# A change to a kernel

A Trainium2 kernel in raw Bass for eight cores. Each change is traced through the code before it is run; then its result is given, and at the end why.

## The inputs

From the reference program:

~~~python
kernel_name = 'mk_decoder_preln_d1_seqx_r4_006ba0'
~~~

The reference program's inputs, by name, type and shape, before any split over the cores:

~~~text
x: float32 [32, 128, 512]
ctx_512: float32 [32, 128, 128]
L0_attn_W_in: float32 [512, 1536]
L0_attn_b_in: float32 [1536]
L0_attn_W_out: float32 [512, 512]
L0_attn_b_out: float32 [512]
L0_attn_gamma: float32 [512]
L0_attn_beta: float32 [512]
L0_ffn_W_r: float32 [8, 512]
L0_ffn_b_r: float32 [8]
L0_ffn_W1: float32 [2048, 512]
L0_ffn_b1: float32 [2048]
L0_ffn_W2: float32 [512, 2048]
L0_ffn_b2: float32 [512]
L0_ffn_A1: float32 [8, 8, 512]
L0_ffn_B1: float32 [8, 2048, 8]
L0_ffn_A2: float32 [8, 8, 2048]
L0_ffn_B2: float32 [8, 512, 8]
~~~

## The kernel

This version passes the check below. Parts that the changes do not touch are left out, as marked.

~~~python
from contextlib import ExitStack
import numpy as np
import concourse.bass as bass
from concourse import mybir
F32 = mybir.dt.float32
F16 = mybir.dt.float16
ALU = mybir.AluOpType
ACT = mybir.ActivationFunctionType
AX = mybir.AxisListType
NCORES = 8
P = 128
BATCH, S, D = 32, 128, 512
ROWS = BATCH // NCORES
GB = 2
NG = ROWS // GB
T = GB * S
KC = D // P
F = 2048
FC = F // P
NH, KVH, DH = 32, 8, 16
HPG = NH // KVH
PAIRS = NH // 2
SLOT = 64
NE, R = 8, 8
ER = NE * R
U1W = ER + NE
ROT = D // 2
EPS = 1e-5
SCORE_SCALE = DH ** -0.5
IDENTITY_WEIGHT = 0.5
LORA_SCALE = 2.0
HUGE = 3.0e38
SX = 2.0 ** 6
SW = 2.0 ** 10
# ... lines 35 to 41 left out
N_COLS = sum(COLS.values())
class Signal:
    def __init__(self, sem, per_group, by=1):
        self.sem, self.per_group, self.by = sem, per_group, by
    def count(self, g, k=None):
        k = self.per_group if k is None else k
        return g * (self.per_group * self.by) + k * self.by
class Chain:
    def __init__(self, eng, sig):
        self.eng, self.sig, self.g, self.n = eng, sig, 0, 0
    def begin(self, g):
        self.g, self.n = g, 0
# ... lines 54 to 56 left out
    def link(self, instruction):
        self.step(instruction)
        self.eng.wait_ge(self.sig.sem, self.sig.count(self.g, self.n))
    def end(self):
        assert self.n == self.sig.per_group, (self.sig.sem, self.n)
def build(nc, x_d, keys_d, ctx_d, kconst_d, w_in_d, cols_d, b_kv_d, w_out_d, b_out_d,
          a1r_d, b_r_d, w1t_d, w2t_d, b2_d, b1t_d, a2t_d, b2t_d, rope_d, kd_d, out_d):
    ctx = ExitStack()
    with ctx:
        def sb(name, shape, dt=F32):
            return ctx.enter_context(nc.sbuf_tensor(name, shape, dt))
        def sem(name):
            return ctx.enter_context(nc.semaphore(name))
        def sig(name, per_group, by=1):
            return Signal(sem(name), per_group, by)
# ... lines 72 to 76 left out
        w1 = sb("w1", [P, 2, KC, F], F16)
        a1r = sb("a1r", [P, KC, 2, U1W], F16)
        a2 = sb("a2", [P, FC, 2, ER], F16)
        lb1h = sb("lb1h", [P, F], F16)
        lb1l = sb("lb1l", [P, F], F16)
        lb2h = sb("lb2h", [P, D], F16)
        lb2l = sb("lb2l", [P, D], F16)
        cols = sb("cols", [P, N_COLS])
        edges = np.cumsum([0, *COLS.values()])
        gamma, beta, bq, b1c = (cols[:, int(a):int(b)] for a, b in zip(edges[:-1], edges[1:]))
        bias_rows = sb("bias_rows", [P, 3 * D], F16)
# ... lines 88 to 95 left out
        small = sb("small", [P, 4, GB])
# ... lines 97 to 101 left out
        X = sb("X", [P, NG, GB, D])
        stat = sb("stat", [P, NG, GB, 6])
        mv = sb("mv", [P, NG, 3, GB, 2])
        nrm = sb("nrm", [P, NG, 11, GB])
        XN = sb("XN", [P, GB, D])
        OUT = sb("OUT", [P, GB, D])
        H1, H2 = (OUT[:, i, :].rearrange("p (s t) -> p s t", s=2) for i in range(2))
        xn1 = [XN, OUT]
# ... lines 110 to 116 left out
        KV = [KV0, part_b(2, 2).rearrange("p (b h n) -> p b h n", b=GB, h=2)]
        ffn_scratch = sb("ffn_scratch", [P, 1536])
        bias_stage = ffn_scratch
# ... lines 120 to 169 left out
        u2, us, z2f, z2g = (T2[:, i // 2, (i % 2) * GB * ER:(i % 2 + 1) * GB * ER].rearrange("p (b e) -> p b e", b=GB)
                            for i in range(4))
        z2s = sin[:, 0:GB * ER].bitcast(F16).rearrange("p (b h e) -> p b h e", b=GB, h=2)
# ... lines 173 to 178 left out
        stages += [(0, 0, KC * U1W), (0, KC * U1W, D), (0, KC * U1W + D, FC * ER)]
        stages += [(i, 0, 2048) for i in range(KC)]
        banks = [ctx.enter_context(nc.psum_tensor(f"bank{i}", [P, 512], F32)) for i in range(8)]
        FB, UB, AB = banks[0:2], banks[2], banks[3:8]
# ... lines 183 to 185 left out
        TURN_B = [[FB[0], FB[1]], [FB[0], FB[1]]]
        KV_B = [[[AB[3], AB[4]], [UB, AB[0]]], [[FB[0], FB[1]], [UB, AB[0]]]]
        Q_B = [[AB[1], AB[2]], [FB[0], FB[1]]]
        A_B = [AB[3], UB]
# ... lines 190 to 195 stand in the diff
        s_w_out = sem("w_out_loaded")
        s_rows = sem("row_constants_loaded")
        s_const = sem("constants_made")
        s_stage = [sem(f"stage{i}_loaded") for i in range(len(stages))]
# ... lines 200 to 207 left out
        x_in = [sem(f"x{g}_loaded") for g in range(NG)]
# ... lines 209 to 211 left out
        norm1 = sig("norm1_ready", 1)
# ... lines 213 to 215 left out
        xnT_ps = sig("xnT_in_psum", GB)
        xg_rdy = sig("xnT_with_gamma_and_beta", GB)
# ... lines 218 to 264 left out
        rho_rdy = sig("rho_ready", 2 * GB)
        zz_rdy = sig("z_parts_ready", 1)
        zT_ps = sig("zT_in_psum", 1)
        zT_rdy = sig("zT_ready", 1)
# ... lines 269 to 275 stand in the diff
        dve_x = sig("vector_step_x", 29 - GB)
        pool_n1 = sig("pool_step_norm1", NORM_STEPS)
        pool_l1 = sig("pool_step_l1", 2 * GB)
        pool_x = sig("pool_step_x", 2 * GB)
# ... lines 280 to 300 left out
        w1_v = w1t_d.rearrange("(k p) n -> p k n", p=P)
        w2_v = w2t_d.rearrange("(c p) n -> p c n", p=P)
        pieces = []
        for k in range(KC):
# ... lines 305 to 324 stand in the diff
            v = places[place][0:rows, first:first + int(np.prod(shape))]
            return v.rearrange("p (a n) -> p a n", a=shape[0]) if len(shape) == 2 else v
        def stage_count(i):
            return 16 * sum(len(pieces[j][0]) for j in range(i + 1) if slot_of[j] == slot_of[i])
        def split_before(i):
            place, first, n = stages[slot_of[i]]
            return max((j + 1 for j in range(i) for q, f, m in [stages[slot_of[j]]]
                        if q == place and f < first + n and first < f + m), default=0)
        def wait_split(eng, n):
            eng.wait_ge(s_lo, n)
        block = ctx.enter_context(nc.Block())
        @block.sync
        def _(sp):
            def load_piece(i):
                if i >= BEFORE_W2:
                    sp.wait_ge(x1_rdy.sem, x1_rdy.count(NG - 1))
                if split_before(i):
                    wait_split(sp, split_before(i))
                for (r0, r1), src in pieces[i][0]:
                    sp.dma_start(staged(i)[r0:r1], src).then_inc(s_stage[slot_of[i]], 16)
            def spread_keys(g):
                for a in range(2):
                    for i, part in enumerate((0, 0, 1)):
                        at = a * SLOT + i * DH
                        sp.dma_start(kx[at:at + DH, :, :, a, :],
                                     kd_d[part, g * GB:(g + 1) * GB].rearrange("b (g d) t -> d b g t", d=DH)).then_inc(kx_in.sem, 16)
            def store_max(g, b):
                sp.wait_ge(mT_rdy.sem, mT_rdy.count(g, b + 1))
                for a in range(2):
# ... lines 354 to 375 stand in the diff
            sp.dma_start(kd_d.rearrange("a b n t -> n a b t"), khl[:, :, :, :]).then_inc(s_kd, 16)
            sp.dma_start(vst[:, :, :], ctx_d[0:GB].rearrange("b t n -> t b n")).then_inc(v_in.sem, 16)
            sp.wait_ge(s_const, N_CONST)
            for a in range(2):
                at = a * SLOT + 3 * DH
# ... lines 381 to 391 stand in the diff
            spread_keys(1)
            for i in range(BEFORE_W2, n_pieces):
                load_piece(i)
            for b in range(GB):
                store_max(1, b)
            for g in range(NG):
                for b in range(GB):
                    sp.wait_ge(out_rdy.sem, out_rdy.count(g, b + 1))
                    sp.dma_start(out_d[g * GB + b], OUT[:, b, :]).then_inc(out_st.sem, 16)
# ... lines 401 to 406 stand in the diff
            pool.memset(idb[:, :], 0.0).then_inc(s_pconst, 1)
            pool.wait_ge(s_pconst, N_PCONST - 2)
            for m in (idf, idb):
# ... lines 410 to 412 left out
            n1, l1, xc = Chain(pool, pool_n1), Chain(pool, pool_l1), Chain(pool, pool_x)
            def rsqrt(chain, dst, src, scratch):
                n = src.shape[-1]
                chain.link(pool.tensor_tensor(scratch, src, small[:, 0, 0:n], ALU.add))
                return pool.tensor_tensor(dst, scratch, small[:, 1, 0:n], ALU.pow)
            def norm_scales(g):
                n1.begin(g)
# ... lines 420 to 429 stand in the diff
                pool.tensor_tensor(n[:, 6, :], n[:, 0, :], ones[:, 0:GB], ALU.add).then_inc(base1.sem, 1)
                n1.end()
            def token_weights(g, b):
                w = wn[:, g, b:b + 1]
                pool.wait_ge(norms.sem, norms.count(g, 2 * (b + 1)))
                l1.link(pool.tensor_tensor(w, ss[:, g, b, 0:1], ss[:, g, b, 1:2], ALU.mult))
                l1.link(pool.tensor_tensor(w, w, small[:, 1, 0:1], ALU.pow))
                pool.tensor_tensor(w, w, small[:, 3, 0:1], ALU.mult).then_inc(wn_rdy.sem, 1)
            def query_norm(g, b):
                pool.wait_ge(stats2.sem, stats2.count(g, b + 1))
                rsqrt(xc, nrm[:, g, 8, b:b + 1], mv[:, g, 1, b, 1:2], nrm[:, g, 7, b:b + 1]).then_inc(norm2.sem, 1)
# ... lines 441 to 447 left out
            def ffn_norm(g, b):
                pool.wait_ge(stats3.sem, stats3.count(g, b + 1))
                rsqrt(xc, nrm[:, g, 9, b:b + 1], mv[:, g, 2, b, 1:2], nrm[:, g, 10, b:b + 1]).then_inc(norm3.sem, 1)
# ... lines 451 to 456 left out
            pool.wait_ge(s_const, N_CONST)
# ... lines 458 to 469 left out
            l1.end()
# ... lines 471 to 475 left out
            xc.end()
            xc.begin(1)
# ... lines 478 to 486 left out
            xc.end()
            for c in range(FC):
                low_weighted(1, c)
        @block.scalar
# ... lines 491 to 498 stand in the diff
            def scale_xn(g, b):
                act.wait_ge(xnT_ps.sem, xnT_ps.count(g, b + 1))
                for k in range(KC):
                    cs = slice(k * P, (k + 1) * P)
                    last = act.activation(xn1[g][:, b, cs], TURN_B[g][b][:, cs], ACT.Identity, scale=gamma[:, k:k + 1], bias=beta[:, k:k + 1])
                last.then_inc(xg_rdy.sem, 1)
            def make_base(g):
                act.wait_ge(base1.sem, base1.count(g))
                act.wait_ge(pool_n1.sem, pool_n1.count(g))
                for b in range(GB):
                    act.wait_ge(xn_rdy.sem, xn_rdy.count(g, b + 1))
                    act.activation(X[:, g, b, :], X[:, g, b, :], ACT.Identity, scale=nrm[:, g, 6, b:b + 1], bias=nrm[:, g, 5, b:b + 1]).then_inc(base_rdy.sem, 1)
            def high_xn(g, b):
                act.wait_ge(xg_rdy.sem, xg_rdy.count(g, b + 1))
                act.activation(xnT[g][:, 0, :, b * S:(b + 1) * S], xn1[g][:, b, :].rearrange("p (k t) -> p k t", k=KC), ACT.Copy, scale=SX).then_inc(xn_hi.sem, 1)
            def kv_norms(g, b):
                act.wait_ge(kv_ps.sem, kv_ps.count(g, b + 1))
                act.activation(KV[g][:, b, 1, ROT:], KV_B[g][b][0][:, ROT:], ACT.Copy).then_inc(k_kept.sem, 1)
                for o in range(2):
                    if o:
                        act.wait_ge(v_turned.sem, v_turned.count(g, b + 1))
                    act.activation(junk[g], KV_B[g][b][o][:, :], ACT.Square, scale=1.0 / (SX * SW), accum_out=ss[:, g, b, o:o + 1]).then_inc(norms.sem, 1)
                    act.wait_ge(norms.sem, norms.count(g, 2 * b + o + 1))
            def scale_q(g, b):
                act.wait_ge(a_rdy.sem, a_rdy.count(g, b + 1))
                act.wait_ge(q_ps.sem, q_ps.count(g, 2 if g else b + 1))
                for c in range(KC):
                    src = Q_B[g][c // 2][:, (c % 2) * T + b * S:(c % 2) * T + (b + 1) * S]
                    act.activation(QA[g][:, b, c, :], src, ACT.Identity,
                                   scale=acol[:, g, b, c:c + 1], bias=bqa[:, g, b, c:c + 1]).then_inc(qa_rdy.sem, 1)
            def high_keys():
                act.wait_ge(s_kc, 16)
                act.activation(khl[:, 0], keys[:, :, :], ACT.Copy, scale=SQ).then_inc(s_khi, 1)
# ... lines 532 to 536 left out
            def high_query(g, b):
                act.wait_ge(q2_rdy.sem, q2_rdy.count(g, b + 1))
                if g:
                    act.wait_ge(qxT_ps.sem, qxT_ps.count(0))
                    act.wait_ge(h3T_ps.sem, h3T_ps.count(0))
                act.activation(Qx[b].rearrange("p h (s e) -> p h s e", e=DH)[:, :, 0:3:2, :],
                               Q2[:, b, :].rearrange("p (h e) -> p h e", h=NH).unsqueeze(2).to_broadcast([P, NH, 2, DH]), ACT.Copy, scale=SQ).then_inc(qx_hi.sem, 1)
            def second_queries(g, b):
                act.wait_ge(qxT_ps.sem, qxT_ps.count(g, 2 * b + 2))
                src = AB[2][:, :].bitcast(F16).rearrange("p (q t) -> p q t", t=P)
                act.activation(QxT[g][b][:, PAIRS // 2:, :], src, ACT.Copy).then_inc(qxT_b.sem, 1)
            def exps(g, b, u):
# ... lines 549 to 553 left out
                act.activation(ex[n % RING], AB[1 + u % 2][:, :], ACT.Exp, scale=SCORE_SCALE / (SQ * SQ), bias=lnsa[:, :]).then_inc(ex_rdy.sem, 1)
            def high_exp(g, b, u):
# ... lines 556 to 559 left out
                act.activation(exh[n % RING], ex[n % RING], ACT.Copy).then_inc(ex_hi_a.sem, 1)
            def high_h3(g, b):
                act.wait_ge(h3T_ps.sem, h3T_ps.count(g, b + 1))
                act.activation(h3T[:, 0, :, b * S:(b + 1) * S], AB[b][:, :].rearrange("p (k t) -> p k t", k=KC), ACT.Copy, scale=SX).then_inc(h3_hi.sem, 1)
# ... lines 564 to 568 left out
            def gelu(g, c, out, product, done, read):
# ... lines 570 to 572 left out
                act.activation(out[:, c % 2, :], HB[g][c][:, 0:T], ACT.Gelu_apprx_tanh, bias=b1c[:, c:c + 1], scale=1.0 / (SX * SW)).then_inc(done.sem, 1)
            def high_hidden(g, c):
                act.wait_ge(t2_rdy.sem, t2_rdy.count(g, c + 1))
                if c >= 2:
                    act.wait_ge(u2_used.sem, u2_used.count(g, c - 1))
                act.activation(t2s[:, c % 2, 0, :], T2[:, c % 2, :], ACT.Copy).then_inc(t2_hi.sem, 1)
                act.wait_ge(hs_rdy.sem, hs_rdy.count(g, c + 1))
# ... lines 580 to 632 stand in the diff
            for c in range(FC + 2):
                if c < FC:
                    gelu(0, c, H1, f1_ps, h1_rdy, hs_rdy)
                if c < GB:
                    high_query(1, c)
# ... lines 638 to 641 left out
                if c in (3, 5):
                    second_queries(1, c // 2 - 1)
                if c in (2, 4):
                    high_values(1, c // 2 - 1)
                if c in W2_HIGH:
                    high_weights(BEFORE_W2 + W2_HIGH.index(c))
# ... lines 648 to 664 left out
        def _(dve):
            dve.memset(ones[:, :], 1.0).then_inc(s_const, 1)
            dve.memset(unit16[:, :], SU).then_inc(s_const, 1)
            dve.memset(vx[:, :, :, DH:DH + 1], SQ).then_inc(s_const, 1)
            dve.memset(lnsa[:, :], float(np.log(SA))).then_inc(s_const, 1)
            dve.memset(bias_rows[:, :], 0.0).then_inc(s_const, 1)
            dve.memset(kx[:, :, :, :, :], 0.0).then_inc(s_const, 1)
            dve.memset(Qx[0], 0.0).then_inc(s_const, 1)
            for e in range(NE):
                dve.memset(descend[:, e:e + 1], float(NE - e)).then_inc(s_const, 1)
            dve.wait_ge(s_cols, 16)
            dve.wait_ge(s_const, N_CONST)
            l1, xc, ff, turned = Chain(dve, dve_l1), Chain(dve, dve_x), Chain(dve, dve_ff), Chain(dve, dve_rot)
            def low_weights(i, part=0, parts=1):
                loads, shape, hi, lo, scale = pieces[i]
                rows, n = lo.shape[0], shape[0] // parts
                cs = slice(part * n, (part + 1) * n)
                dve.wait_ge(s_hi, i + 1)
                low = dve.scalar_tensor_tensor(lo[:, cs], staged(i, rows)[:, cs], scale, hi[0:rows, cs], ALU.mult, ALU.subtract)
                if part == parts - 1:
                    low.then_inc(s_lo, 1)
            def low_keys():
                dve.wait_ge(s_khi, 1)
                dve.scalar_tensor_tensor(khl[:, 1], keys[:, :, :], SQ, khl[:, 0], ALU.mult, ALU.subtract).then_inc(s_klo, 1)
# ... lines 689 to 695 stand in the diff
                    stats(st1, g, 0, b, stats1)
            def norm_x(g):
# ... lines 698 to 709 stand in the diff
                dve.wait_ge(kv_ps.sem, kv_ps.count(g, b + 1))
                by_cos, by_sin = rot[b][:, 0], rot[b][:, 1]
                def turn_half(h):
                    half = KV_B[g][b][h]
                    turned.step(dve.tensor_tensor(by_cos[:, h], half[:, 0:ROT], cos, ALU.mult))
                    for o in range(2):
                        turned.step(dve.tensor_tensor(by_sin[:, h, o::2], half[:, 1 - o:ROT:2], sin[:, o::2], ALU.mult))
                turn_half(1)
                dve.wait_ge(turned.sig.sem, turned.sig.count(g, turned.n))
                dve.memset(fence[:, 0:1], 0.0).then_inc(v_turned.sem, 1)
                dve.wait_ge(norms.sem, norms.count(g, 2 * b + 1))
                turn_half(0)
                dve.wait_ge(turned.sig.sem, turned.sig.count(g, turned.n))
                turned.step(dve.tensor_tensor(by_cos, by_cos, by_sin, ALU.add))
                dve.wait_ge(norms.sem, norms.count(g, 2 * b + 2))
                dve.tensor_tensor(KV[g][:, b, 0, ROT:], KV_B[g][b][1][:, ROT:], KV[g][:, b, 1, ROT:], ALU.mult).then_inc(kv_used.sem, 1)
                dve.wait_ge(turned.sig.sem, turned.sig.count(g, turned.n))
                dve.wait_ge(kv_used.sem, kv_used.count(g, b + 1))
                dve.tensor_tensor(KV[g][:, b, 0, 0:ROT], by_cos[:, 0, :], by_cos[:, 1, :], ALU.mult).then_inc(pr_rdy.sem, 1)
            def make_a(g, b):
                dve.wait_ge(a_ps.sem, a_ps.count(g, b + 1))
                sums = A_B[g][:, b * KC:(b + 1) * KC]
                l1.link(dve.tensor_scalar(acol[:, g, b, :], sums, IDENTITY_WEIGHT, None, ALU.add))
                dve.scalar_tensor_tensor(bqa[:, g, b, :], acol[:, g, b, :], SX * SW, bq, ALU.mult, ALU.mult).then_inc(a_rdy.sem, 1)
            def make_x1(g, b):
                dve.wait_ge(y_ps.sem, y_ps.count(g, b + 1))
                dve.wait_ge(base_rdy.sem, base_rdy.count(g, b + 1))
                dve.scalar_tensor_tensor(X[:, g, b, :], Y_B[g][b][:, :], 1.0 / (SX * SW), X[:, g, b, :], ALU.mult, ALU.add).then_inc(x1_rdy.sem, 1)
            def stats_x1(g, b):
                dve.wait_ge(x1_rdy.sem, x1_rdy.count(g, b + 1))
                stats(st2, g, 1, b, stats2)
            def make_query(g, b):
                dve.wait_ge(norm2.sem, norm2.count(g, b + 1))
                dve.tensor_scalar(Q2[:, b, :], X[:, g, b, :], mv[:, g, 1, b, 0:1], nrm[:, g, 8, b:b + 1], ALU.subtract, ALU.mult).then_inc(q2_rdy.sem, 1)
# ... lines 744 to 747 left out
            def low_query(g, b):
                if g:
                    dve.wait_ge(qxT_ps.sem, qxT_ps.count(0))
                    dve.wait_ge(h3T_ps.sem, h3T_ps.count(0))
                if b:
                    xc.link(dve.memset(Qx[b][:, :, 3 * DH:SLOT], 0.0))
                dve.wait_ge(qx_hi.sem, qx_hi.count(g, b + 1))
                dve.scalar_tensor_tensor(Qx[b][:, :, DH:2 * DH], Q2[:, b, :].rearrange("p (h e) -> p h e", h=NH), SQ, Qx[b][:, :, 0:DH], ALU.mult, ALU.subtract).then_inc(qx_lo.sem, 1)
            def first_queries(g, b):
                dve.wait_ge(qxT_ps.sem, qxT_ps.count(g, 2 * b + 1))
                src = AB[1][:, :].bitcast(F16).rearrange("p (q t) -> p q t", t=P)
                dve.tensor_copy(QxT[g][b][:, 0:PAIRS // 2, :], src).then_inc(qxT_a.sem, 1)
# ... lines 760 to 842 left out
            def weigh_hidden(g, c):
# ... lines 844 to 853 left out
                dve.scalar_tensor_tensor(HS[:, s, :], H1[:, s, :], SH, T2[:, s, :], ALU.mult, ALU.add).then_inc(hs_rdy.sem, 1)
# ... lines 855 to 857 left out
            def adapter_out(g):
# ... lines 859 to 861 left out
                ff.link(dve.tensor_reduce(T2[:, 0, :].rearrange("p (b e) -> p b e", e=ER).unsqueeze(3),
                                          UBv.rearrange("p b h e -> p b e h"), AX.X, ALU.add))
# ... lines 864 to 866 left out
                ff.link(masked(z2f[:, :, :], us[:, :, :], 2))
                ff.link(masked(z2g[:, :, :], u2[:, :, :], 5))
                ff.link(dve.tensor_tensor(z2f[:, :, :], z2f[:, :, :], z2g[:, :, :], ALU.add))
                ff.link(dve.tensor_scalar(z2s[:, :, 0, :], z2f[:, :, :], 1.0 / SW, None, ALU.mult))
                dve.scalar_tensor_tensor(z2s[:, :, 1, :], z2f[:, :, :], 1.0 / SW, z2s[:, :, 0, :], ALU.mult, ALU.subtract).then_inc(z2_rdy.sem, 1)
# ... lines 872 to 874 left out
            def add_b2(g, b):
                dve.scalar_tensor_tensor(X[:, g, b, :], b2b[:, :], both[:, b:b + 1], X[:, g, b, :], ALU.mult, ALU.add).then_inc(b2_added.sem, 1)
            def output(g, b, bank):
                dve.wait_ge(yf_ps.sem, yf_ps.count(g, b + 1))
                dve.wait_ge(b2_added.sem, b2_added.count(g, b + 1))
                dve.scalar_tensor_tensor(OUT[:, b, :], bank[:, :], w1st[:, b:b + 1], X[:, g, b, :], ALU.mult, ALU.add).then_inc(out_rdy.sem, 1)
            def end_row(g, b, h):
# ... lines 882 to 963 stand in the diff
                if n == 13:
                    make_h3(0, 0)
                if n == 15:
# ... lines 967 to 971 left out
            make_x1(1, 0)
# ... lines 973 to 975 left out
            make_x1(1, 1)
            st2.end()
            st2.begin(1)
            for b in range(GB):
                stats_x1(1, b)
            st2.end()
# ... lines 982 to 984 left out
            xc.end()
# ... lines 986 to 1057 left out
        def _(pe):
# ... lines 1059 to 1065 left out
            def turn(src, b, bank, src_count, done):
                pe.wait_ge(*src_count)
                for k in range(KC):
                    last = pe.transpose(bank[:, k * P:(k + 1) * P], src[:, b, k * P:(k + 1) * P], idf[:, :])
# ... lines 1070 to 1084 left out
            def project_kv(g, b, half):
                if half == 0:
                    pe.wait_ge(xn_lo.sem, xn_lo.count(g, b + 1))
                    if (g, b) == (1, 0):
                        pe.wait_ge(xg_rdy.sem, xg_rdy.count(1))
# ... lines 1090 to 1092 left out
                bs = slice(b * S, (b + 1) * S)
# ... lines 1094 to 1101 left out
                if half == 1:
                    pe.wait_ge(s_bias_lo, 1)
                    for h in range(2):
                        last = mm(out[h][:, :], unit16[:, :], bias_rows[:, h * D:(h + 1) * D], start=False, stop=True, skip_group_check=True)
                    last.then_inc(kv_ps.sem, 1)
            def project_q(g, c, ts):
                for k in range(KC):
                    for xp, wp in PASSES:
                        last = mm(Q_B[g][c // 2][:, (c % 2) * T + ts.start:(c % 2) * T + ts.stop], w_in[:, wp, k, c * P:(c + 1) * P], xnT[g][:, xp, k, ts],
# ... lines 1111 to 1117 stand in the diff
                    last = project_q(0, c, slice(b * S, (b + 1) * S))
                last.then_inc(q_ps.sem, 1)
            def group_q(c):
                if c == 0:
                    kv_free(1, 0)
                last = project_q(1, c, slice(0, T))
                if c % 2 == 1:
                    last.then_inc(q_ps.sem, 1)
            def sum_tokens(g, b):
                if b:
                    pe.wait_ge(a_rdy.sem, a_rdy.count(g, b))
                else:
                    kv_free(g, 1 if g else 0)
                pe.wait_ge(pr_rdy.sem, pr_rdy.count(g, b + 1))
                pe.wait_ge(wn_rdy.sem, wn_rdy.count(g, b + 1))
                for c in range(KC):
                    col = b * KC + c
                    last = mm(A_B[g][:, col:col + 1], KV[g][:, b, 0, c * P:(c + 1) * P], wn[:, g, b:b + 1], start=True, stop=True)
                last.then_inc(a_ps.sem, 1)
            def project_y(g, b, chunks):
                if chunks[0] == 0:
                    pe.wait_ge(qa_rdy.sem, qa_rdy.count(g, KC * (b + 1)))
                    if g == 0:
                        pe.wait_ge(s_w_out, 16)
                        if b:
                            pe.wait_ge(a_rdy.sem, a_rdy.count(0))
                    else:
                        pe.wait_ge(qa_rdy.sem, qa_rdy.count(1))
                for c in chunks:
                    mm(Y_B[g][b][:, :], QA[g][:, b, c, :], w_out[:, c, :], start=(c == 0), stop=False, skip_group_check=True)
                if chunks[-1] == KC - 1:
                    mm(Y_B[g][b][:, :], unit16[:, :], bias_rows[:, 2 * D:], start=False, stop=True, skip_group_check=True).then_inc(y_ps.sem, 1)
            def turn_queries(g, b):
                pe.wait_ge(qx_lo.sem, qx_lo.count(g, b + 1))
                pe.wait_ge(qx_hi.sem, qx_hi.count(g, b + 1))
                if b:
                    pe.wait_ge(qxT_a.sem, qxT_a.count(g, b))
                    pe.wait_ge(qxT_b.sem, qxT_b.count(g, b))
                elif g == 0:
                    pe.wait_ge(qa_rdy.sem, qa_rdy.count(0))
                else:
                    pe.wait_ge(rhoB_rdy.sem, rhoB_rdy.count(0))
                for q in range(PAIRS):
                    dst = AB[1 + q // 8][:, :].bitcast(F16)[:, (q % 8) * P:(q % 8 + 1) * P]
                    last = pe.transpose(dst, Qx[b][:, 2 * q:2 * q + 2, :].rearrange("p h e -> p (h e)"), idb[:, :])
                    if q % 8 == 7:
                        last.then_inc(qxT_ps.sem, 1)
# ... lines 1165 to 1169 left out
            def scores_for_max(g, b, u):
# ... lines 1171 to 1184 left out
                for q in range(2):
                    last = mm(bank[:, q * 2 * P:(q + 1) * 2 * P], QxT[g][b][:, 2 * u + q, :],
                              kx[:, b, u, :, :].rearrange("p h t -> p (h t)"), start=True, stop=True)
                last.then_inc(sc_ps.sem, 1)
            def shifted_scores(g, b, u):
# ... lines 1190 to 1196 left out
                for a in range(2):
                    last = mm(AB[1 + u % 2][:, a * 2 * P:(a + 1) * 2 * P], kx[:, b, u, a, :],
                              QxT[g][b][:, 2 * u:2 * u + 2, :].rearrange("p q t -> p (q t)"), start=True, stop=True)
                last.then_inc(st_ps.sem, 1)
            def weigh_values(g, b, u):
# ... lines 1202 to 1211 left out
                for a in range(2):
                    for q in range(2):
                        at = (HPG * (u % 4) + 2 * q + a) * (DH + 1)
                        out = AB[3 + u // 4][:, at:at + DH + 1]
                        cs = slice((a * 2 + q) * P, (a * 2 + q + 1) * P)
# ... lines 1217 to 1219 left out
                        last = mm(out, lo, vx[:, b, u, 0:DH + 1], start=False, stop=True, skip_group_check=True)
                last.then_inc(pv_done.sem, 1)
            def adapter_and_router(g, b):
# ... lines 1223 to 1225 left out
                for k in range(KC):
                    mm(AB[0][:, at:at + 2 * U1W], h3T[:, 0, k, bs], a1r[:, k, :, :].rearrange("p h w -> p (h w)"),
                       start=(k == 0), stop=False, skip_group_check=True)
                    last = mm(AB[0][:, at:at + U1W], h3T[:, 1, k, bs], a1r[:, k, 0, :], start=False, stop=(k == KC - 1), skip_group_check=True)
                last.then_inc(u1_ps.sem, 1)
            def turn_routing(g):
                pe.wait_ge(zz_rdy.sem, zz_rdy.count(g))
                for k in range(2):
                    for b in range(GB):
                        dst = AB[0][:, 0:T].bitcast(F16)[:, (k * GB + b) * S:(k * GB + b + 1) * S]
                        last = pe.transpose(dst, zz[:, b, k].rearrange("p h e -> p (h e)"), idb[:, :])
                last.then_inc(zT_ps.sem, 1)
                pe.wait_ge(drho_rdy.sem, drho_rdy.count(g))
                for b in range(GB):
                    last = mm(AB[1][:, b * S:(b + 1) * S], ones[:, :], drho[:, b, :], start=True, stop=True)
                last.then_inc(rho_ps.sem, 1)
            def hidden(g, c):
# ... lines 1243 to 1251 left out
                cs = slice(c * P, (c + 1) * P)
# ... lines 1253 to 1256 left out
            def adapter_in(g, c, k):
                cs = slice(c * P, (c + 1) * P)
# ... lines 1259 to 1271 left out
            def second_down(g, c):
                pe.wait_ge(t2_lo.sem, t2_lo.count(g, c + 1))
                pe.wait_ge(t2_hi.sem, t2_hi.count(g, c + 1))
                for b in range(GB):
                    bs = slice(b * S, (b + 1) * S)
                    last = down(c, b * 2 * ER, t2s[:, c % 2, 0, bs], t2s[:, c % 2, 1, bs], c == 0 and b == 0)
                last.then_inc(u2_used.sem, 1)
            def sum_down(g, c):
                pe.wait_ge(hs_lo.sem, hs_lo.count(g, c + 1))
                pe.wait_ge(hs_hi.sem, hs_hi.count(g, c + 1))
                for b in range(GB):
                    bs = slice(b * S, (b + 1) * S)
                    last = down(c, (2 + b) * 2 * ER, hs[:, 0, c, bs], hs[:, 1, c, bs], False)
# ... lines 1285 to 1304 left out
            def turn_z2(g):
                pe.wait_ge(z2_rdy.sem, z2_rdy.count(g))
                for b in range(GB):
                    dst = UB[:, 0:GB * S // 2].bitcast(F16)[:, b * S:(b + 1) * S]
                    last = pe.transpose(dst, z2s[:, b].rearrange("p h e -> p (h e)"), idb[:, :])
                last.then_inc(z2T_ps.sem, 1)
# ... lines 1311 to 1315 left out
            pe.wait_ge(s_const, N_CONST)
# ... lines 1317 to 1320 left out
            project_kv(0, 0, 0)
            project_kv(0, 0, 1)
            row_q(0)
            turn_xn(1, 0)
            turn_xn(1, 1)
            project_kv(0, 1, 0)
            sum_tokens(0, 0)
# ... lines 1328 to 1366 stand in the diff
            turn_h3(0, 1)
            adapter_and_router(0, 1)
            for c in range(AHEAD):
                hidden(0, c)
# ... lines 1371 to 1380 left out
            for c in range(FC + 2):
                at = divmod(2 * (c - 4), KVH)
                if AHEAD + 3 <= c < FC:
                    hidden(0, c)
                if 4 <= c < 12:
                    scores_for_max(1, *at)
# ... lines 1387 to 1455 left out
                sum_down(1, c)
            for c in range(FC - 2, FC):
                width_out_last(1, c)
# ... lines 1459 to 1465 stand in the diff
N_ROWS = 2
W2_HIGH = (2, 4, 6, 8)
W2_LOW = (3, 4, 6, 12, 13, 14, 15, 16)
W2_BESIDE = (2, (0, 1, 1, 1, 1, 1, 1, 1, 1, 1, 1, 1, 1, 1, 1, 1, 0, 0, 0, 0), 6, 4)
PER_CORE = ("x", "keys", "ctx")
def kernel(**inputs):
# ... lines 1472 to 1481 left out
    feeds = [
# ... lines 1483 to 1486 left out
        ("cols", np.concatenate([columns(a["L0_attn_gamma"]), columns(a["L0_attn_beta"]), columns(a["L0_attn_b_in"][:D]),
# ... lines 1488 to 1501 left out
    for name, v in feeds:
# ... lines 1503 to 1506 left out
        args.append(nc.dram_tensor(f"in_{name}", one.shape, mybir.dt.from_np(one.dtype), kind="ExternalInput").ap())
    args.append(nc.dram_tensor("keys_split", (2, ROWS, P, S), F16, kind="Internal").ap())
    args.append(nc.dram_tensor("out_x", (ROWS, S, D), F32, kind="ExternalOutput").ap())
# ... lines 1510 to 1512 left out
~~~

## The check

Each version is built for the chip and then run in the instruction-level simulator with its race detector on. The run must end, and the outputs must be finite and agree with the reference within bounds. A version can fail by a data race, a semaphore race, a deadlock, NaN or inf, wrong values, a read of memory that it has not written, or a refusal by the build. The simulator fills memory that was never written with NaN and refuses most reads of bytes that still belong to an earlier tile.

## Change 1, to the kernel above

~~~diff
--- before.py
+++ after.py
@@ -190,6 +190,7 @@
         Y_B = [[AB[4], AB[3]], [FB[0], FB[1]]]
         s_cols = sem("columns_loaded")
         s_rope = sem("rope_loaded")
+        s_stage_zero = sem("bias_stage_cleared")
         s_bias = sem("bias_rows_loaded")
         s_bias_hi = sem("bias_high_made")
         s_bias_lo = sem("bias_low_made")
@@ -269,7 +270,7 @@
         drho_rdy = sig("rho_diagonal_ready", GB)
         rho_ps = sig("rho_rows_in_psum", 1)
         rhoB_rdy = sig("rho_rows_ready", 1)
-        dve_s1 = sig("vector_step_stats1", GB)
+        dve_s1 = sig("vector_step_stats1", 2 * GB)
         dve_l1 = sig("vector_step_l1", GB)
         dve_rot = sig("vector_step_rotation", 7 * GB)
         dve_s2 = sig("vector_step_stats2", GB)
@@ -305,20 +306,20 @@
             pieces.append(([((0, P), w_in_v[:, k, D:])], (2 * D,), w_in[:, 0, k, D:], w_in[:, 1, k, D:], SW))
         for k in range(KC):
             pieces.append(([((0, P), w_in_v[:, k, 0:D])], (D,), w_in[:, 0, k, 0:D], w_in[:, 1, k, 0:D], SW))
+        for k in range(KC):
+            pieces.append(([((0, P), w1_v[:, k, :])], (F,), w1[:, 0, k, :], w1[:, 1, k, :], SW))
         pieces.append(([((0, P), a1r_d.rearrange("(k p) n -> p k n", p=P))], (KC, U1W), a1r[:, :, 0, :], a1r[:, :, 1, :], SW))
+        pieces.append(([((0, ER), b1t_d), ((ER, P), b1t_d)], (F,), lb1h[:, :], lb1l[:, :], LORA_SCALE * SW))
         pieces.append(([((0, ER), b2t_d), ((ER, P), b2t_d)], (D,), lb2h[:, :], lb2l[:, :], LORA_SCALE * SW))
         pieces.append(([((0, P), a2t_d.rearrange("(c p) n -> p c n", p=P))], (FC, ER), a2[:, :, 0, :], a2[:, :, 1, :], SW))
-        pieces.append(([((0, ER), b1t_d), ((ER, P), b1t_d)], (F,), lb1h[:, :], lb1l[:, :], LORA_SCALE * SW))
-        for k in range(KC):
-            pieces.append(([((0, P), w1_v[:, k, :])], (F,), w1[:, 0, k, :], w1[:, 1, k, :], SW))
         for k in range(KC):
             pieces.append(([((0, P), w2_v[:, 4 * k:4 * k + 4, :])], (4, D), w2[:, 0, 4 * k:4 * k + 4, :], w2[:, 1, 4 * k:4 * k + 4, :], SW))
         n_pieces = len(pieces)
-        A1R = 2 * KC
-        B1T = A1R + 3
-        W1 = A1R + 4
+        W1 = 2 * KC
+        A1R = W1 + KC
+        B1T = A1R + 1
         BEFORE_W2 = n_pieces - KC
-        slot_of = [0, 1, 2, 3, 5, 6, 7, 8, 9, 10, 11, 4, 13, 12, 13, 12, 14, 15, 4, 14]
+        slot_of = [0, 1, 2, 3, 5, 6, 7, 8, 13, 12, 4, 13, 9, 4, 10, 11, 14, 15, 4, 14]
         def staged(i, rows=P):
             shape = pieces[i][1]
             place, first, _ = stages[slot_of[i]]
@@ -354,22 +355,24 @@
                     for i in range(2):
                         at = a * SLOT + 3 * DH + i
                         sp.dma_start(QxT[g][b][at:at + 1, :, :], mT[a * PAIRS:(a + 1) * PAIRS, b, i, :]).then_inc(mT_in[b].sem, 16)
+            sp.dma_start(X[:, 0, :, :], x_d[0:GB].rearrange("b s d -> s b d")).then_inc(x_in[0], 16)
+            sp.dma_start(cols[:, :], cols_d).then_inc(s_cols, 16)
+            load_piece(0)
+            sp.wait_ge(s_stage_zero, 1)
             for at in (0, 32):
                 sp.dma_start(bias_stage[at:at + 1, 0:2 * D], b_kv_d.unsqueeze(0)).then_inc(s_bias, 16)
                 sp.dma_start(bias_stage[at:at + 1, 2 * D:], b_out_d.unsqueeze(0)).then_inc(s_bias, 16)
-            sp.dma_start(cols[:, :], cols_d).then_inc(s_cols, 16)
-            sp.dma_start(X[:, 0, :, :], x_d[0:GB].rearrange("b s d -> s b d")).then_inc(x_in[0], 16)
-            for i in range(KC):
+            for i in range(1, KC):
                 load_piece(i)
             sp.dma_start(X[:, 1, :, :], x_d[GB:2 * GB].rearrange("b s d -> s b d")).then_inc(x_in[1], 16)
             sp.dma_start(rope[:, :, :], rope_d).then_inc(s_rope, 16)
-            for i in range(KC, A1R):
+            for i in range(KC, W1):
                 load_piece(i)
             sp.dma_start(w_out[:, :, :], w_out_d.rearrange("(k p) n -> p k n", p=P)).then_inc(s_w_out, 16)
             sp.dma_start(keys[:, :, :], keys_d.rearrange("b n t -> n b t")).then_inc(s_kc, 16)
             sp.dma_start(b2b[:, :], b2_d.partition_broadcast(P)).then_inc(s_rows, 16)
             sp.dma_start(brb[:, :], b_r_d.partition_broadcast(P)).then_inc(s_rows, 16)
-            for i in range(A1R, W1 + 1):
+            for i in range(W1, W1 + 3):
                 load_piece(i)
             sp.wait_ge(s_khi, 1)
             sp.wait_ge(s_klo, 1)
@@ -381,11 +384,13 @@
                 sp.dma_start(kx[at:at + DH, :, :, a, :], kconst_d).then_inc(s_kconst, 16)
             sp.wait_ge(s_kd, 16)
             spread_keys(0)
-            load_piece(W1 + 1)
+            load_piece(W1 + 3)
+            load_piece(A1R)
+            for i in (A1R + 2, A1R + 3):
+                load_piece(i)
             store_max(0, 0)
-            load_piece(W1 + 2)
+            load_piece(B1T)
             store_max(0, 1)
-            load_piece(W1 + 3)
             sp.wait_ge(v_lo.sem, v_lo.count(0))
             sp.dma_start(vst[:, :, :], ctx_d[GB:2 * GB].rearrange("b t n -> t b n")).then_inc(v_in.sem, 16)
             sp.wait_ge(st_ps.sem, st_ps.count(0))
@@ -401,6 +406,7 @@
             sp.wait_ge(out_st.sem, out_st.count(NG - 1))
         @block.gpsimd
         def _(pool):
+            pool.memset(bias_stage[0:64, :], 0.0).then_inc(s_stage_zero, 1)
             for i, v in enumerate((EPS, -0.5, -1.0, (1.0 - IDENTITY_WEIGHT) / (SX * SW) ** 2)):
                 pool.memset(small[:, i, :], v).then_inc(s_pconst, 1)
             pool.memset(idf[:, :], 0.0).then_inc(s_pconst, 1)
@@ -420,10 +426,8 @@
                 pool.wait_ge(stats1.sem, stats1.count(g))
                 mean, var = mv[:, g, 0, :, 0], mv[:, g, 0, :, 1]
                 n = nrm[:, g]
+                pool.tensor_tensor(n[:, 4, :], n[:, 3, :], small[:, 1, :], ALU.pow).then_inc(norm1.sem, 1)
                 n1.link(pool.tensor_tensor(n[:, 7, :], var, small[:, 0, :], ALU.add))
-                n1.link(pool.tensor_tensor(n[:, 2, :], n[:, 7, :], small[:, 0, :], ALU.mult))
-                n1.link(pool.tensor_tensor(n[:, 3, :], n[:, 2, :], var, ALU.add))
-                pool.tensor_tensor(n[:, 4, :], n[:, 3, :], small[:, 1, :], ALU.pow).then_inc(norm1.sem, 1)
                 n1.link(pool.tensor_tensor(n[:, 0, :], n[:, 7, :], small[:, 1, :], ALU.pow))
                 n1.link(pool.tensor_tensor(n[:, 1, :], n[:, 0, :], mean, ALU.mult))
                 n1.step(pool.tensor_tensor(n[:, 5, :], n[:, 1, :], small[:, 2, :], ALU.mult))
@@ -491,8 +495,7 @@
         def _(act):
             act.wait_ge(s_bias, 16 * 4)
             act.wait_ge(s_const, N_CONST)
-            for at in (0, 32):
-                act.activation(bias_rows[at:at + 1, :], bias_stage[at:at + 1, :], ACT.Copy, scale=SX).then_inc(s_bias_hi, 1)
+            act.activation(bias_rows[0:64, :], bias_stage[0:64, :], ACT.Copy, scale=SX).then_inc(s_bias_hi, 1)
             def high_weights(i):
                 act.wait_ge(s_stage[slot_of[i]], stage_count(i))
                 act.activation(pieces[i][2], staged(i), ACT.Copy, scale=pieces[i][4]).then_inc(s_hi, 1)
@@ -580,53 +583,45 @@
                 act.activation(hs[:, 0, c, :], HS[:, c % 2, :], ACT.Copy).then_inc(hs_hi.sem, 1)
             high_weights(0)
             high_weights(1)
-            act.wait_ge(s_cols, 16)
-            scale_xn(0, 0)
             high_xn(0, 0)
-            for i in range(2, KC):
+            high_weights(2)
+            high_xn(0, 1)
+            for i in range(3, W1):
                 high_weights(i)
-            scale_xn(0, 1)
-            high_xn(0, 1)
-            for i in range(KC, A1R):
-                high_weights(i)
+            kv_norms(0, 0)
+            wait_split(act, W1)
             scale_xn(1, 0)
-            kv_norms(0, 0)
-            wait_split(act, A1R)
             high_xn(1, 0)
+            make_base(0)
+            scale_q(0, 0)
+            kv_norms(0, 1)
             scale_xn(1, 1)
             high_xn(1, 1)
-            scale_q(0, 0)
-            kv_norms(0, 1)
-            make_base(0)
             high_keys()
-            for i in range(A1R, A1R + 2):
-                high_weights(i)
+            high_weights(W1)
+            high_query(0, 0)
             scale_q(0, 1)
-            high_weights(A1R + 2)
-            act.wait_ge(s_const, N_CONST)
-            high_query(0, 0)
+            second_queries(0, 0)
+            high_weights(W1 + 1)
             kv_norms(1, 0)
-            make_base(1)
-            second_queries(0, 0)
             high_query(0, 1)
-            high_weights(B1T)
-            high_weights(W1)
-            kv_norms(1, 1)
+            high_weights(W1 + 2)
             second_queries(0, 1)
             high_values(0, 0)
             high_values(0, 1)
-            high_weights(W1 + 1)
-            high_weights(W1 + 2)
+            high_weights(W1 + 3)
             for n in range(GB * KVH):
                 exps(0, *divmod(n, KVH))
                 if n % 2:
                     high_exp(0, *divmod(n - 1, KVH))
                 if n == 0:
-                    scale_q(1, 0)
-                if n == 5:
-                    high_weights(W1 + 3)
-                if n == 3:
-                    scale_q(1, 1)
+                    kv_norms(1, 1)
+                if n in (1, 4, 6, 8):
+                    high_weights(A1R + (1, 4, 6, 8).index(n))
+                if n in (11, 13):
+                    scale_q(1, n // 2 - 5)
+                if n == 9:
+                    make_base(1)
             high_h3(0, 0)
             high_h3(0, 1)
             router_exps(0)
@@ -689,7 +684,12 @@
             def stats(chain, g, norm, b, sig_):
                 chain.link(dve.bn_stats(stat[:, g, b, :], X[:, g, b, :]))
                 dve.memset(fence[:, 0:1], 0.0)
-                dve.bn_aggr(mv[:, g, norm, b, :], stat[:, g, b, :]).then_inc(sig_.sem, 1)
+                aggr = dve.bn_aggr(mv[:, g, norm, b, :], stat[:, g, b, :])
+                if norm:
+                    aggr.then_inc(sig_.sem, 1)
+                else:
+                    chain.link(aggr)
+                    dve.tensor_scalar(nrm[:, g, 3, b:b + 1], mv[:, g, 0, b, 1:2], 1.0 + EPS, EPS * EPS, ALU.mult, ALU.add).then_inc(sig_.sem, 1)
             def stats_x(g):
                 dve.wait_ge(x_in[g], 16)
                 for b in range(GB):
@@ -698,12 +698,18 @@
                 dve.wait_ge(norm1.sem, norm1.count(g))
                 for b in range(GB):
                     dve.tensor_scalar(xn1[g][:, b, :], X[:, g, b, :], mv[:, g, 0, b, 0:1], nrm[:, g, 4, b:b + 1], ALU.subtract, ALU.mult).then_inc(xn_rdy.sem, 1)
+            def scale_first_xn(b):
+                dve.wait_ge(xnT_ps.sem, xnT_ps.count(0, b + 1))
+                for k in range(KC):
+                    cs = slice(k * P, (k + 1) * P)
+                    last = dve.tensor_scalar(xn1[0][:, b, cs], TURN_B[0][b][:, cs], gamma[:, k:k + 1], beta[:, k:k + 1], ALU.mult, ALU.add)
+                last.then_inc(xg_rdy.sem, 1)
             def low_xn(g, b):
                 dve.wait_ge(xn_hi.sem, xn_hi.count(g, b + 1))
                 bs = slice(b * S, (b + 1) * S)
                 dve.scalar_tensor_tensor(xnT[g][:, 1, :, bs], xn1[g][:, b, :].rearrange("p (k t) -> p k t", k=KC), SX, xnT[g][:, 0, :, bs], ALU.mult, ALU.subtract).then_inc(xn_lo.sem, 1)
             def low_bias():
-                dve.wait_ge(s_bias_hi, 2)
+                dve.wait_ge(s_bias_hi, 1)
                 dve.scalar_tensor_tensor(bias_rows[32:33, :], bias_stage[32:33, :], SX, bias_rows[32:33, :], ALU.mult, ALU.subtract).then_inc(s_bias_lo, 1)
             def multiply_kv(g, b):
                 dve.wait_ge(s_rope, 16)
@@ -882,82 +888,83 @@
                 divide_values(g, b, h)
                 add_attention(g, b, h)
             st1, st2 = Chain(dve, dve_s1), Chain(dve, dve_s2)
-            low_bias()
             st1.begin(0)
             st2.begin(0)
             stats_x(0)
             st1.end()
+            norm_x(0)
             low_weights(0)
-            norm_x(0)
+            scale_first_xn(0)
             low_weights(1)
+            low_xn(0, 0)
+            scale_first_xn(1)
+            low_weights(2)
+            low_xn(0, 1)
+            low_weights(3)
+            low_bias()
             st1.begin(1)
             stats_x(1)
             st1.end()
-            low_xn(0, 0)
-            for i in range(2, KC):
-                low_weights(i)
-            low_xn(0, 1)
             norm_x(1)
-            for i in range(KC, A1R):
+            for i in range(KC, W1):
                 low_weights(i)
             l1.begin(0)
             turned.begin(0)
             multiply_kv(0, 0)
             low_xn(1, 0)
             make_a(0, 0)
-            low_xn(1, 1)
             multiply_kv(0, 1)
             turned.end()
+            low_xn(1, 1)
             low_keys()
-            for i in range(A1R, A1R + 2):
-                low_weights(i)
+            low_weights(W1)
+            xc.begin(0)
+            make_x1(0, 0)
+            stats_x1(0, 0)
+            make_query(0, 0)
+            low_query(0, 0)
             make_a(0, 1)
             l1.end()
             l1.begin(1)
             turned.begin(1)
-            xc.begin(0)
-            make_x1(0, 0)
-            stats_x1(0, 0)
-            low_weights(A1R + 2)
-            make_query(0, 0)
+            first_queries(0, 0)
+            low_weights(W1 + 1)
             make_x1(0, 1)
             stats_x1(0, 1)
-            low_query(0, 0)
-            multiply_kv(1, 0)
-            make_query(0, 1)
-            first_queries(0, 0)
-            low_query(0, 1)
             for u in range(KVH):
                 take_max(0, 0, u)
                 if u == 1:
-                    low_weights(B1T)
+                    make_query(0, 1)
+                if u == 3:
+                    low_query(0, 1)
                 if u == 4:
+                    low_weights(W1 + 2)
+                if u == 6:
                     first_queries(0, 1)
-            multiply_kv(1, 1)
-            turned.end()
+            multiply_kv(1, 0)
             for u in range(KVH):
                 take_max(0, 1, u)
                 if u == 1:
                     split_max(0, 0)
                 if u in (2, 3):
                     low_values(0, u - 2)
-                if u == 4:
-                    make_a(1, 0)
-                    low_weights(W1)
-                if u == 6:
-                    make_a(1, 1)
-            l1.end()
             split_max(0, 1)
-            low_weights(W1 + 1)
+            low_weights(W1 + 3)
             for n in range(GB * KVH):
                 if n % 2:
                     split_exp(0, *divmod(n, KVH))
                 if n == 7:
                     end_row(0, 0, 0)
-                if n == 2:
-                    low_weights(W1 + 2)
-                if n == 10:
-                    low_weights(W1 + 3)
+                if n == 1:
+                    multiply_kv(1, 1)
+                    turned.end()
+                if n in (2, 4, 6, 8):
+                    low_weights(A1R + n // 2 - 1)
+                if n == 5:
+                    make_a(1, 0)
+                if n == 9:
+                    make_a(1, 1)
+                    l1.end()
                 if n == 11:
                     end_row(0, 0, 1)
                     stats_x2(0, 0)
@@ -1111,7 +1118,7 @@
                                   start=(k == 0 and (xp, wp) == PASSES[0]), stop=(k == KC - 1 and (xp, wp) == PASSES[-1]), skip_group_check=True)
                 return last
             def row_q(b):
-                wait_split(pe, A1R)
+                wait_split(pe, W1)
                 if b:
                     pe.wait_ge(qa_rdy.sem, qa_rdy.count(0, KC))
                 for c in range(KC):
@@ -1328,39 +1335,35 @@
             project_kv(0, 1, 1)
             project_y(0, 0, range(KC))
             row_q(1)
+            sum_tokens(0, 1)
+            turn_queries(0, 0)
             project_kv(1, 0, 0)
-            sum_tokens(0, 1)
-            project_kv(1, 0, 1)
             project_y(0, 1, range(KC))
-            turn_queries(0, 0)
-            project_kv(1, 1, 0)
             for u in range(KVH):
                 scores_for_max(0, 0, u)
                 if u == 1:
-                    project_kv(1, 1, 1)
-                if u == 3:
+                    project_kv(1, 0, 1)
+                if u == 4:
                     turn_queries(0, 1)
-                if u in (4, 6):
-                    group_q(u // 2 - 2)
-            sum_tokens(1, 0)
             for u in range(KVH):
                 scores_for_max(0, 1, u)
                 if u == 1:
                     turn_max(0, 0)
-                if u in (1, 3):
-                    group_q(2 + u // 2)
-                if u == 5:
-                    sum_tokens(1, 1)
+                if u in (2, 5):
+                    project_kv(1, 1, u // 3)
             turn_max(0, 1)
             for n in range(GB * KVH + LAG):
                 if n < GB * KVH:
                     shifted_scores(0, *divmod(n, KVH))
                 if n >= LAG:
                     weigh_values(0, *divmod(n - LAG, KVH))
-                if 12 <= n < 12 + KC:
-                    project_y(1, 0, [n - 12])
+                if n in (2, 4, 6, 8):
+                    group_q(n // 2 - 1)
+                if n in (5, 9):
+                    sum_tokens(1, n // 8)
                 if n == 17:
                     turn_h3(0, 0)
+            project_y(1, 0, range(KC))
             project_y(1, 1, range(KC))
             wait_split(pe, A1R + 1)
             adapter_and_router(0, 0)
@@ -1459,7 +1462,7 @@
             turn_z2(1)
             for b in range(GB):
                 adapter_up(1, b, YL[b])
-NORM_STEPS = 6
+NORM_STEPS = 4
 WARM_UP = (90, 36, 16, 24)
 N_PCONST = 8
 N_CONST = 7 + NE
~~~

### Trace

1. The diff, in order.
 - New semaphore s_stage_zero. dve_s1 goes to 2*GB steps.
 - Pieces are reordered: W1 = 8, A1R = 12, B1T = 13, with a new slot_of.
 - SP: x and cols load first, the bias loads wait on s_stage_zero, and piece loads move.
 - Pool clears bias_stage[0:64], and norm_scales loses two steps (NORM_STEPS = 4).
 - Act: one bias copy over 64 rows, and a new order of kv_norms, make_base, scale_q, queries and weights.
 - DVE: stats gains a tensor_scalar into nrm[3], scale_first_xn is new, low_bias waits for 1, and the order of multiply_kv, make_a and queries changes.
 - PE: project_kv(1,*), group_q, sum_tokens(1,*) and project_y(1,0) move.

2. Do the norm steps still agree? Before, n3 = (var+EPS)*EPS + var. Now DVE computes var*(1+EPS)+EPS*EPS, the same value. `chain.link(aggr)` waits for mv before the tensor_scalar reads it, and stats1 is raised by that tensor_scalar. Pool waits stats1 before the pow on n3. Chain use is 2 links for each of 2 rows = 4 = 2*GB. Group norm 1 keeps one link per row, 2 = GB. Pool steps are n7, n0, n1, n5 = 4 = NORM_STEPS. All agree.

3. Can the bias rows read unwritten bytes? Pool writes rows 0 to 63 of bias_stage. SP waits s_stage_zero >= 1, then writes rows 0 and 32 with four DMAs of 16. Act waits s_bias 64 and s_const N_CONST, after the memset of bias_rows. Its copy leaves zeros off rows 0 and 32. low_bias waits s_bias_hi 1, which is all that is raised. Closed.

4. Is scale_first_xn ordered and legal? DVE waited s_cols 16 before defining its work. The op has one PSUM tensor input (FB[b]) and two fp32 [P,1] scalars, and it writes SBUF XN. xnT_ps orders it after the transposes of row b. Do xg_rdy increments from two engines mix? DVE gives values 1 and 2. Act's high_xn(0,1) waits for 2 before scale_xn(1,0) raises 3. The removed act wait on s_cols is covered through s_lo >= 8, which DVE raises after its own s_cols wait. Closed.

5. Do the staged pieces still line up? low_weights runs 0..3, 4..7, 8, 9, 10, 11, then 12, 13, 14, 15 at n = 2, 4, 6, 8. The high copies run in the same order. Load order is 8, 9, 10, 11, 12, 14, 15, 13. Piece 11 (slot 13) needs s_lo at least 9 for piece 8. Pieces 12, 14 and 15 lie in place 0 over piece 9 and need at least 10. Piece 13 (slot 4) follows piece 10 and needs at least 11. The place 0 columns 0..288, 288..800 and 800..1824 do not overlap. Index and count agree; the first stage entries are left out.

6. Does each engine's new order let the others advance? Up to the group 0 queries:
 - PE: row_q(1), sum_tokens(0,1), turn_queries(0,0), project_kv(1,0,0), project_y(0,1), then scores_for_max(0,0,u) with project_kv(1,0,1) after u = 1.
 - Act: high_query(0,0), scale_q(0,1), second_queries(0,0), high_weights(9), kv_norms(1,0), high_query(0,1), high_weights(10).
 - DVE: low_query(0,0), make_a(0,1), first_queries(0,0), low_weights(9), make_x1(0,1), stats_x1(0,1), then the first take_max loop, with make_query(0,1) at u = 1, low_query(0,1) at u = 3 and low_weights(10) at u = 4. `multiply_kv(1, 0)` stands after that loop.

7. What does Act need in kv_norms(1,0)? First `act.wait_ge(kv_ps.sem, kv_ps.count(g, b + 1))`, met once PE finishes project_kv(1,0,1). PE can reach it, right after scores_for_max(0,0,1). The o = 0 Square follows. For o = 1 it executes `act.wait_ge(v_turned.sem, v_turned.count(g, b + 1))`. The calls use GB rows per group, so with GB = 2 this is 2 + 1 = 3. The declaration of v_turned is left out, but its only printed increment is one per multiply_kv, and the wait is indexed by row.

8. Who raises v_turned to 3? The line is `dve.memset(fence[:, 0:1], 0.0).then_inc(v_turned.sem, 1)` inside multiply_kv. Calls (0,0) and (0,1) give 2. The third is multiply_kv(1,0), after take_max(0,0,7). The old copy, before make_query(0,1), has been removed.

9. Can DVE reach it? At u = 3 it enters low_query(0,1). With g = 0 and b = 1 it clears a part of Qx[1], then `dve.wait_ge(qx_hi.sem, qx_hi.count(g, b + 1))` asks for 2. high_query(0,0) raised 1. The second increment is in high_query(0,1), which Act has queued behind kv_norms(1,0). Act is stopped there at v_turned >= 3. So Act waits for DVE's multiply_kv(1,0), and DVE waits for Act's high_query(0,1).

10. Could another route break the ring? Each engine's stream is in program order, and these waits sit in those streams. No other engine raises qx_hi or v_turned in the printed code. Even without u = 3, low_weights(10) at u = 4 waits s_hi 11, also behind kv_norms(1,0) on Act. PE then stops as well: turn_queries(0,1) at u = 4 waits qx_lo 2. In the old order DVE ran multiply_kv(1,0) before low_query(0,1), so this ring was absent.

11. Remaining places. In the exp loop, Act's kv_norms(1,1) at n = 0 pairs with DVE's multiply_kv(1,1) at n = 1, and kv_norms waits there on v_turned, which DVE raises after split_exp(1). That split needs exps(1), queued on Act behind kv_norms(1,1) at n = 0. Act waits for v_turned 4, while DVE does split_exp(0,1) first at n = 1. This looks like a second ring, though split_exp's lines are left out. The bank of turn_max is also left out, so AB[0] sharing cannot be judged.

12. Weighing. The norm, bias, gamma and staging changes close. The ring in steps 7 to 9 depends on fixed program order, so it arises on every schedule, and it comes before the exp loop. No race is shown earlier by the printed lines. The forecast is a run that stops with Act at v_turned, DVE at qx_hi and PE at qx_lo.

Verdict before the run: it deadlocks (chance of passing: 3 in 100).

### Result

The version deadlocked.

~~~text
DeadlockException: Deadlock detected!
simulate(): machine quiescent with 22 timeline(s) still parked — deadlock:
  core 0 I-102: parked on SemWait { wait: SyncWait { sync_type: semaphore, id: 172, ant_name: Some("max_rows_split"), wait_mode: sem_ge_imm, wait_value: Some(1), wait_reg: None }, receive_overhead_ns: 0 }
  core 0 I-1208: parked on SemWait { wait: SyncWait { sync_type: semaphore, id: 162, ant_name: Some("qx_high"), wait_mode: sem_ge_imm, wait_value: Some(2), wait_reg: None }, receive_overhead_ns: 7 }
  core 0 I-213: parked on SemWait { wait: SyncWait { sync_type: semaphore, id: 150, ant_name: Some("kv_norms_ready"), wait_mode: sem_ge_imm, wait_value: Some(6), wait_reg: None }, receive_overhead_ns: 35 }
[cut]
~~~

## Trying a fix

Steps 7 to 9 found it: qx_high >= 2 is DVE in low_query(0,1). kv_norms_ready >= 6 matches Pool's token_weights(1,0); max_rows_split >= 1 is likely SP's store_max(0,0). With Act's order kept, DVE must raise v_turned to 3 first. Step 11's likely second ring is mended too.

~~~diff
--- before.py
+++ after.py
@@ -935,4 +935,5 @@
                 take_max(0, 0, u)
                 if u == 1:
+                    multiply_kv(1, 0)
                     make_query(0, 1)
                 if u == 3:
@@ -942,5 +943,4 @@
                 if u == 6:
                     first_queries(0, 1)
-            multiply_kv(1, 0)
             for u in range(KVH):
                 take_max(0, 1, u)
@@ -956,5 +956,5 @@
                 if n == 7:
                     end_row(0, 0, 0)
-                if n == 1:
+                if n == 0:
                     multiply_kv(1, 1)
                     turned.end()
~~~

PE can finish project_kv(1,0,1) after scores 1, so DVE's multiply_kv(1,0) frees Act for high_query(0,1) before DVE waits on it. At n = 0, multiply_kv(1,1) meets kv_norms(1,1) before any split_exp. Counts of the rotation chain stay the same. The main risk is hidden: turn_max may share AB[0], or rot and KV[1] may share bytes with the exp buffers, now that group 1 lives longer. Chance of passing: 57 in 100.

The patched version passed the check.

The patched version passed, in the simulator only and not on a chip. The patch cures the first ring by moving `multiply_kv(1, 0)` to `u == 1`; that gives up its place behind all eight `take_max(0, 0, u)` steps. Both moves ran together, so the one to `n == 0` is not proven needed by itself. The second ring and the `store_max(0, 0)` waiter are guesses at left-out lines, marked as likely.

## Why change 1 failed

The deciding rule is that a wait stops everything behind it in its own engine's stream, so two in-order streams must take their handoffs in a compatible order. It comes from the code and the failing run. Before the change, `multiply_kv(1, 0)` stood ahead of `low_query(0, 1)`, and `multiply_kv(1, 1)` ahead of the exp loop. The Trainium skill's page on debugging hangs lists unsatisfiable semaphore waits as a cause of hangs, so a chip would hang too.

The trace in hindsight. The forecast was right. Step 9 decided it, with steps 7 and 8 supplying the count of 3 for `v_turned`. The message's visible part does not print the Act and PE waits of step 12. Step 11 rests partly on left-out lines of `split_exp`; the patched version lacks that possible second ring, but the failing run stopped before it. Step 5 rests on the left-out first stage entries, and step 7 on the left-out lines of `scores_for_max`. The doubt about the bank of `turn_max` is answered only as far as the passing run reaches.

To carry over. When a change reorders the streams of engines that hand work to each other, write the streams side by side. For each wait that moved, or whose producer moved, check that the producer does not stand behind a wait that only later work of the blocked engine can satisfy, directly or through another engine.
